# A change to a kernel

A Trainium2 kernel in Tile. Each change is traced through the code before it is run; then its result is given, and at the end why.

## The inputs

The reference program's inputs, by name, type and shape:

~~~text
L0_attn_x: float32 [16, 512, 128]
L0_attn_ln1_w: float32 [4, 128]
L0_attn_ln1_b: float32 [4, 128]
L0_attn_attn_w: float32 [4, 128, 384]
L0_attn_attn_b: float32 [4, 384]
L0_attn_aproj_w: float32 [4, 128, 128]
L0_attn_aproj_b: float32 [4, 128]
L0_attn_ln2_w: float32 [4, 128]
L0_attn_ln2_b: float32 [4, 128]
L0_attn_fc_w: float32 [4, 128, 512]
L0_attn_fc_b: float32 [4, 512]
L0_attn_mproj_w: float32 [4, 512, 128]
L0_attn_mproj_b: float32 [4, 128]
L0_ffn_router_w: float32 [8, 128]
L0_ffn_w_gate: float32 [8, 128, 256]
L0_ffn_w_up: float32 [8, 128, 256]
L0_ffn_w_down: float32 [8, 256, 128]
L1_attn_W_qkv: float32 [128, 3072]
L1_attn_W_out: float32 [1024, 128]
L1_ffn_router_weight: float32 [32, 128]
L1_ffn_router_bias: float32 [32]
L1_ffn_gate_w: float32 [32, 64, 128]
L1_ffn_up_w: float32 [32, 64, 128]
L1_ffn_down_w: float32 [32, 128, 64]
L1_ffn_shared_gate_w: float32 [128, 128]
L1_ffn_shared_up_w: float32 [128, 128]
L1_ffn_shared_down_w: float32 [128, 128]
~~~

## The kernel

This version passes the check below.

~~~python
import math
from contextlib import ExitStack
import numpy as np
import concourse.bass as bass
import concourse.tile as tile
from concourse import mybir
from concourse._compat import with_exitstack
F32 = mybir.dt.float32
BF16 = mybir.dt.bfloat16
AF = mybir.ActivationFunctionType
ALU = mybir.AluOpType
AX = mybir.AxisListType
P = 128
NB = 16
S = 512
NBLK = S // P
L = 4
NE0, HID0, K0 = 8, 256, 2
NE1, K1, NG, KG = 32, 4, 4, 2
NCH = 8
DH = 64
EPS = 1e-5
BIG = 1e30
MAGIC = 12582912.0
TWO_PI_BELOW = 6.283185
STEPS_M, STEPS_0, STEPS_1 = 41, 13, 21
LAG = 5
C_DHT, C_CEN, C_ID, C_TURN, C_TURN0, C_DESC, C_MEAN, C_MEAN0, C_G = 0, 128, 256, 384, 512, 640, 672, 673, 674
C_END = C_G + S
V_AB, V_FB, V_LN1W, V_LN1B, V_PB, V_LN2W, V_LN2B, V_MB, V_END = 0, 3, 7, 8, 9, 10, 11, 12, 13
W_QKV, W_PROJ, W_FC, W_MP, W_END = 0, 3, 4, 8, 12
B_Q, B_K, B_O, B_END = 0, 1, 2, 3
SWAP = [(i + 16) % 32 for i in range(32)]
@with_exitstack
def recurrent_kernel(ctx: ExitStack, tc: tile.TileContext, a, out):
    nc = tc.nc
    const = ctx.enter_context(tc.tile_pool(name="const", bufs=1))
    dram = ctx.enter_context(tc.tile_pool(name="dram", bufs=1, space=bass.MemoryType.DRAM))
    wl = ctx.enter_context(tc.tile_pool(name="wl", bufs=L))
    wf = ctx.enter_context(tc.tile_pool(name="wf", bufs=1))
    small = ctx.enter_context(tc.tile_pool(name="small", bufs=4))
    cst = const.tile([P, C_END], F32, name="cst")
    nc.sync.dma_start(cst, a["cst"])
    rw0 = const.tile([P, NE0], F32, name="rw0")
    nc.sync.dma_start(rw0, a["rw0"])
    vec = const.tile([P, L, V_END], F32, name="vec")
    nc.sync.dma_start(vec, a["vec"])
    lw = []
    for l in range(L):
        t = wl.tile([P, W_END, P], F32, tag="lw", name=f"lw{l}")
        nc.sync.dma_start(t, a["lw"][l])
        lw.append(t)
    rw1 = const.tile([P, NE1], F32, name="rw1")
    nc.sync.dma_start(rw1, a["rw1"])
    rb1 = const.tile([P, NE1], F32, name="rb1")
    nc.sync.dma_start(rb1, a["rb1"])
    msk = const.tile([P, 2 * P], F32, name="msk")
    nc.sync.dma_start(msk, a["msk"])
    idb = const.tile([P, P], BF16, name="idb")
    nc.sync.dma_start(idb, a["idb"])
    sel0 = const.tile([3 * NE0, NE0 * P], BF16, name="sel0")
    nc.sync.dma_start(sel0, a["sel0"])
    sel1 = const.tile([3 * NE1, NE1 * DH], BF16, name="sel1")
    nc.sync.dma_start(sel1, a["sel"])
    dht = cst[:, C_DHT : C_DHT + P]
    centre = cst[:, C_CEN : C_CEN + P]
    ident = cst[:, C_ID : C_ID + P]
    mean_col = cst[:, C_MEAN : C_MEAN + 1]
    basis = cst[:, C_TURN : C_TURN + P]
    basis0 = cst[:, C_TURN0 : C_TURN0 + P]
    mean_col0 = cst[:, C_MEAN0 : C_MEAN0 + 1]
    filt = cst[:, C_G : C_G + S]
    def desc(n):
        return cst[:, C_DESC + 32 - n : C_DESC + 32]
    nhalf = const.tile([P, NBLK], F32, name="nhalf")
    nc.gpsimd.memset(nhalf, -0.5)
    x1, xn1, g1 = (
        [dram.tile([P, S], F32, name=f"{n}_{b}", tag=f"{n}_{b}") for b in range(NB)] for n in ("x1", "xn1", "g1")
    )
    bias = const.tile([P, L, 10], F32, name="bias")
    turned = const.tile([P, L, 2], F32, name="turned")
    def fold(l, pa, pc, pool):
        w, v = lw[l], vec[:, l, :]
        pb = pa(f"pb{l}")
        for j in range(3):
            nc.tensor.matmul(
                pb[:, j : j + 1], lhsT=w[:, W_QKV + j, :], rhs=v[:, V_LN1B : V_LN1B + 1], start=True, stop=True
            )
        for j in range(4):
            nc.tensor.matmul(
                pb[:, 3 + j : 4 + j], lhsT=w[:, W_FC + j, :], rhs=v[:, V_LN2B : V_LN2B + 1], start=True, stop=True
            )
        for j, c in enumerate((V_PB, V_MB)):
            nc.tensor.matmul(pb[:, 8 + j : 9 + j], lhsT=basis, rhs=v[:, c : c + 1], start=True, stop=True)
        nc.vector.tensor_add(bias[:, l, :7], pb[:, :7], v[:, V_AB : V_AB + 7])
        nc.vector.tensor_copy(turned[:, l, :], pb[:, 8:10])
        nc.vector.tensor_scalar(bias[:, l, 7:], bias[:, l, :3], 1.0 / (2.0 * math.pi), 0.25, ALU.mult, ALU.add)
        for first, n, c in ((W_QKV, 3, V_LN1W), (W_FC, 4, V_LN2W)):
            blk = w[:, first : first + n, :]
            nc.vector.tensor_scalar_mul(blk, blk, v[:, c : c + 1])
            pw = pc(f"pw{l}{n}")
            nc.tensor.matmul(pw[:, : n * P], lhsT=basis0, rhs=blk.rearrange("p j m -> p (j m)"), start=True, stop=True)
            nc.vector.tensor_copy(blk.rearrange("p j m -> p (j m)"), pw[:, : n * P])
        tr = pool.tile([P, 5, P], F32, tag="wt", name=f"wt{l}")
        trf = tr.rearrange("p j m -> p (j m)")
        pt = pa(f"pt{l}")
        nc.tensor.matmul(pt[:, :P], lhsT=w[:, W_PROJ, :], rhs=dht, start=True, stop=True)
        nc.scalar.copy(trf[:, :P], pt[:, :P])
        pt = pc(f"pm{l}")
        for j in range(4):
            nc.tensor.transpose(pt[:, j * P : (j + 1) * P], w[:, W_MP + j, :], ident)
        nc.scalar.copy(trf[:, P:], pt)
        for j0, n, first in ((0, 1, W_PROJ), (1, 4, W_MP)):
            pt = pa(f"pu{l}{n}")
            for j in range(n):
                nc.tensor.matmul(pt[:, j * P : (j + 1) * P], lhsT=tr[:, j0 + j, :], rhs=basis, start=True, stop=True)
            nc.vector.tensor_copy(w[:, first : first + n, :].rearrange("p j m -> p (j m)"), pt[:, : n * P])
    def norm(src, dst, sq, bank, name, xs=None):
        if xs is not None:
            xc = bank(f"xc_{name}")
            nc.tensor.matmul(xc, lhsT=centre, rhs=src, start=True, stop=True)
            nc.scalar.activation(sq, xc, AF.Square)
            nc.scalar.copy(xs, xc)
        else:
            nc.scalar.activation(sq, src, AF.Square)
        pv = bank(f"pv_{name}")
        for k in range(NBLK):
            nc.tensor.matmul(
                pv[:, k : k + 1],
                lhsT=sq[:, k * P : (k + 1) * P],
                rhs=mean_col if xs is not None else mean_col0,
                start=True,
                stop=True,
            )
        yield
        ve = small.tile([P, NBLK], F32, tag="ve", name=f"ve_{name}")
        nc.vector.tensor_scalar_add(ve, pv[:, :NBLK], EPS)
        rs = small.tile([P, NBLK], F32, tag="rs", name=f"rs_{name}")
        nc.gpsimd.tensor_tensor(rs, in0=ve, in1=nhalf, op=ALU.pow)
        bc = bank(f"bc_{name}")
        for k in range(NBLK):
            nc.tensor.matmul(
                bc[:, k * P : (k + 1) * P],
                lhsT=rs[:, k : k + 1].to_broadcast([P, P]),
                rhs=ident,
                start=True,
                stop=True,
            )
        nc.vector.tensor_mul(dst, bc, src if xs is None else xs)
        yield
    def first_max(dst, work, ng, n, name):
        m = small.tile([P, ng], F32, tag="tkm", name=f"m_{name}")
        nc.vector.tensor_reduce(m, work, axis=AX.X, op=ALU.max)
        c = small.tile([P, ng, n], F32, tag="tkc", name=f"c_{name}")
        nc.vector.tensor_tensor(c, work, m.unsqueeze(2).to_broadcast([P, ng, n]), op=ALU.is_equal)
        nc.vector.tensor_tensor(c, c, desc(n).unsqueeze(1).to_broadcast([P, ng, n]), op=ALU.mult)
        cm = small.tile([P, ng], F32, tag="tkn", name=f"cm_{name}")
        nc.vector.tensor_reduce(cm, c, axis=AX.X, op=ALU.max)
        nc.vector.tensor_tensor(dst, c, cm.unsqueeze(2).to_broadcast([P, ng, n]), op=ALU.is_equal)
        return m
    def drop(work, oh):
        nc.vector.scalar_tensor_tensor(work, in0=oh, scalar=-3.0e38, in1=work, op0=ALU.mult, op1=ALU.add)
    def top_k(mask, work, ng, n, k, name):
        first_max(mask, work, ng, n, f"{name}0")
        last = mask
        for i in range(1, k):
            drop(work, last)
            last = small.tile([P, ng, n], F32, tag="tko", name=f"oh_{name}{i}")
            first_max(last, work, ng, n, f"{name}{i}")
            nc.vector.tensor_add(mask, mask, last)
    def to_rows(gates, n, pool, bank, tag, name):
        parts = small.tile([P, NBLK, 3, n], BF16, tag=f"gp{n}", name=f"gp_{name}", bufs=2)
        nc.vector.tensor_copy(parts[:, :, 0, :], gates)
        nc.vector.tensor_sub(gates, gates, parts[:, :, 0, :])
        nc.vector.tensor_copy(parts[:, :, 1, :], gates)
        nc.vector.tensor_sub(parts[:, :, 2, :], gates, parts[:, :, 1, :])
        gt = pool.tile([3 * n, S], BF16, tag=tag, name=f"gt_{name}", bufs=2)
        pg = bank(f"pt_{name}", BF16)
        for k in range(NBLK):
            nc.tensor.transpose(
                pg[: 3 * n, k * P : (k + 1) * P], parts[:, k, :, :].rearrange("p c e -> p (c e)"), idb
            )
        nc.scalar.copy(gt, pg[: 3 * n, :])
        return gt
    def ffn0(b, pool, ps, given):
        name = f"e{b}"
        x = pool.tile([P, S], F32, tag="x", name=f"x_{name}", bufs=2)
        nc.sync.dma_start(x, a["xT"][:, b * S : (b + 1) * S])
        xn = pool.tile([P, S], F32, tag="xn", name=f"xn_{name}", bufs=2)
        sq = pool.tile([P, S], F32, tag="h", name=f"sq_{name}", bufs=3)
        xs = pool.tile([P, S], F32, tag="h", name=f"xs_{name}", bufs=3)
        yield from norm(x, xn, sq, ps["b"], name, xs)
        pz = ps["b"](f"pz_{name}")
        nc.tensor.matmul(pz, lhsT=basis, rhs=xn, start=True, stop=True)
        z = pool.tile([P, S], F32, tag="z", name=f"z_{name}", bufs=4)
        nc.scalar.copy(z, pz)
        given[b] = [z, None]
        pl = ps["b"](f"pl_{name}")
        for k in range(NBLK):
            nc.tensor.matmul(
                pl[:, k * NE0 : (k + 1) * NE0], lhsT=xn[:, k * P : (k + 1) * P], rhs=rw0, start=True, stop=True
            )
        plv = pl[:, : NBLK * NE0].rearrange("p (k e) -> p k e", e=NE0)
        work = small.tile([P, NBLK, NE0], F32, tag="wk0", name=f"wk_{name}", bufs=1)
        nc.vector.tensor_copy(work, plv)
        sg = small.tile([P, NBLK, NE0], F32, tag="sg0", name=f"sg_{name}", bufs=1)
        nc.scalar.activation(sg, work, AF.Sigmoid)
        mask = small.tile([P, NBLK, NE0], F32, tag="mk0", name=f"mk_{name}", bufs=1)
        top_k(mask, work, NBLK, NE0, K0, f"{name}tk")
        yield
        nc.vector.tensor_mul(sg, sg, mask)
        den = small.tile([P, NBLK], F32, tag="den", name=f"den_{name}")
        nc.vector.tensor_reduce(den, sg, axis=AX.X, op=ALU.add)
        nc.vector.tensor_scalar_add(den, den, 1e-10)
        nc.vector.reciprocal(den, den)
        nc.vector.tensor_tensor(sg, sg, den.unsqueeze(2).to_broadcast([P, NBLK, NE0]), op=ALU.mult)
        gt = to_rows(sg, NE0, pool, ps["b"], "gt0", name)
        yield
        acc = ps["acc"](f"acc_{name}")
        for e in range(NE0):
            w = wf.tile([P, 6, P], F32, tag="ew0", name=f"w_{name}{e}", bufs=3)
            nc.sync.dma_start(w, a["ew0"][e])
            gb = ps["b"](f"gb_{name}{e}")
            nc.tensor.matmul(gb, lhsT=sel0[:, e * P : (e + 1) * P], rhs=gt, start=True, stop=True)
            xg = pool.tile([P, S], F32, tag="xg", name=f"xg_{name}{e}", bufs=2)
            nc.vector.tensor_mul(xg, gb, xn)
            for c in range(HID0 // P):
                pg = ps["g"](f"pg_{name}{e}{c}")
                nc.tensor.matmul(pg, lhsT=w[:, c, :], rhs=xn, start=True, stop=True)
                pu = ps["u"](f"pu_{name}{e}{c}")
                nc.tensor.matmul(pu, lhsT=w[:, 2 + c, :], rhs=xg, start=True, stop=True)
                h = pool.tile([P, S], F32, tag="h", name=f"h_{name}{e}{c}", bufs=3)
                nc.scalar.activation(h, pg, AF.Silu)
                nc.vector.tensor_mul(h, pu, h)
                nc.tensor.matmul(
                    acc,
                    lhsT=w[:, 4 + c, :],
                    rhs=h,
                    start=(e == 0 and c == 0),
                    stop=(e == NE0 - 1 and c == HID0 // P - 1),
                )
            yield
        g0 = pool.tile([P, S], F32, tag="g0", name=f"g0_{name}", bufs=3)
        nc.scalar.activation(g0, acc, AF.Silu)
        given[b][1] = g0
        yield
    def route1(xn, pool, bank, name):
        pl = bank(f"pl_{name}")
        for k in range(NBLK):
            nc.tensor.matmul(
                pl[:, k * NE1 : (k + 1) * NE1], lhsT=xn[:, k * P : (k + 1) * P], rhs=rw1, start=True, stop=True
            )
        shape = [P, NBLK, NE1]
        sc = small.tile(shape, F32, tag="sc1", name=f"sc_{name}", bufs=1)
        nc.scalar.activation(sc, pl[:, : NBLK * NE1].rearrange("p (k e) -> p k e", e=NE1), AF.Sigmoid)
        sfc = small.tile(shape, F32, tag="sf1", name=f"sfc_{name}", bufs=1)
        nc.vector.tensor_tensor(sfc, sc, rb1.unsqueeze(1).to_broadcast(shape), op=ALU.add)
        gv = sfc.rearrange("p k (g i) -> p (k g) i", g=NG)
        n8 = NE1 // NG
        oh = small.tile([P, NBLK * NG, n8], F32, tag="oh1", name=f"oh_{name}", bufs=1)
        m1 = first_max(oh, gv, NBLK * NG, n8, f"{name}ga")
        rest = small.tile([P, NBLK * NG, n8], F32, tag="re1", name=f"re_{name}", bufs=1)
        nc.vector.scalar_tensor_tensor(rest, in0=oh, scalar=-3.0e38, in1=gv, op0=ALU.mult, op1=ALU.add)
        gs = small.tile([P, NBLK, NG], F32, tag="gs1", name=f"gs_{name}", bufs=1)
        gsf = gs.rearrange("p k g -> p (k g)")
        nc.vector.tensor_reduce(gsf, rest, axis=AX.X, op=ALU.max)
        nc.vector.tensor_add(gsf, gsf, m1)
        yield
        gm = small.tile([P, NBLK, NG], F32, tag="gm1", name=f"gm_{name}", bufs=1)
        top_k(gm, gs, NBLK, NG, KG, f"{name}gb")
        nc.vector.tensor_tensor(
            gv, gv, gm.rearrange("p k g -> p (k g)").unsqueeze(2).to_broadcast([P, NBLK * NG, n8]), op=ALU.mult
        )
        mask = small.tile(shape, F32, tag="mk1", name=f"mk_{name}", bufs=1)
        top_k(mask, sfc, NBLK, NE1, K1, f"{name}ge")
        nc.vector.tensor_mul(sc, sc, mask)
        den = small.tile([P, NBLK], F32, tag="den", name=f"den_{name}")
        nc.vector.tensor_reduce(den, sc, axis=AX.X, op=ALU.add)
        nc.vector.tensor_scalar_add(den, den, 1e-20)
        nc.vector.reciprocal(den, den)
        nc.vector.tensor_scalar_mul(den, den, 2.5)
        nc.vector.tensor_tensor(sc, sc, den.unsqueeze(2).to_broadcast(shape), op=ALU.mult)
        gt = to_rows(sc, NE1, pool, bank, "gt1", name)
        yield
        return gt
    def ffn1(b, pool, ps):
        name = f"m{b}"
        x = pool.tile([P, S], F32, tag="x", name=f"x_{name}", bufs=2)
        nc.sync.dma_start(x, x1[b])
        xn = pool.tile([P, S], F32, tag="xm", name=f"xn_{name}", bufs=2)
        sq = pool.tile([P, S], F32, tag="h", name=f"sq_{name}", bufs=3)
        xs = pool.tile([P, S], F32, tag="h", name=f"xs_{name}", bufs=3)
        yield from norm(x, xn, sq, ps["b"], name, xs)
        nc.sync.dma_start(xn1[b], xn)
        gt = yield from route1(xn, pool, ps["b"], name)
        acc = ps["acc"](f"acc_{name}")
        for c in range(NE1 // 2 + 1):
            shared = c == NE1 // 2
            w = wf.tile([P, 3, P], F32, tag="ew1", name=f"w_{name}{c}", bufs=4)
            nc.sync.dma_start(w, a["ew1"][c])
            pg = ps["g"](f"pg_{name}{c}")
            nc.tensor.matmul(pg, lhsT=w[:, 0, :], rhs=xn, start=True, stop=True)
            pu = ps["u"](f"pu_{name}{c}")
            nc.tensor.matmul(pu, lhsT=w[:, 1, :], rhs=xn, start=True, stop=True)
            h = pool.tile([P, S], F32, tag="h", name=f"h_{name}{c}", bufs=3)
            nc.scalar.activation(h, pg, AF.Silu)
            nc.vector.tensor_mul(h, pu, h)
            if not shared:
                gb = ps["b"](f"gb_{name}{c}")
                nc.tensor.matmul(gb, lhsT=sel1[:, c * P : (c + 1) * P], rhs=gt, start=True, stop=True)
                nc.vector.tensor_mul(h, gb, h)
            nc.tensor.matmul(acc, lhsT=w[:, 2, :], rhs=h, start=(c == 0), stop=shared)
            yield
        g = pool.tile([P, S], F32, tag="x", name=f"g_{name}", bufs=2)
        nc.scalar.activation(g, acc, AF.Silu)
        nc.sync.dma_start(g1[b], g)
        yield
    def mixer_layer(l, s, big, A, bank, pool, name):
        w = lw[l]
        qkv = big.rearrange("p (i c) t -> p i c t", c=4)
        sq, h, z = big[:, 1, :], big[:, 9, :], big[:, 0, :]
        yield from norm(s, h, sq, bank, f"{name}a")
        raw, turns = qkv[:, :, 0, :], qkv[:, :, 3, :]
        for i in range(3):
            pq = bank(f"pq_{name}{i}")
            nc.tensor.matmul(pq, lhsT=w[:, W_QKV + i, :], rhs=h, start=True, stop=True)
            nc.scalar.activation(qkv[:, i, 0, :], pq, AF.Identity, bias=bias[:, l, i : i + 1])
            nc.sync.dma_start(qkv[8:, i, 2, :], qkv[: P - 8, i, 0, :])
            nc.sync.dma_start(qkv[:8, i, 2, :], qkv[P - 8 :, i, 0, :])
            nc.scalar.activation(
                qkv[:, i, 3, :], pq, AF.Identity, bias=bias[:, l, 7 + i : 8 + i], scale=1.0 / (2.0 * math.pi)
            )
            nc.gpsimd.memset(qkv[:, i, 1, 0:1], 0.0)
            d = (qkv[:, i, 0, 1:S], qkv[:, i, 0, 0 : S - 1])
            nc.gpsimd.tensor_sub(qkv[:, i, 1, 1:S], *(d if i == 2 else d[::-1]))
        yield
        n = A[:, 0:3, :]
        nc.vector.tensor_scalar_add(n, turns, MAGIC)
        nc.vector.scalar_tensor_tensor(turns, in0=n, scalar=-MAGIC, in1=turns, op0=ALU.add, op1=ALU.subtract)
        for i in range(3):
            nc.scalar.activation(
                qkv[:, i, 3, :], qkv[:, i, 3, :], AF.Sin, scale=TWO_PI_BELOW if i == 1 else -TWO_PI_BELOW
            )
        yield
        q, k, vv = (qkv[:, i, :, :] for i in range(3))
        g = pool.tile([P, S], F32, tag="g", name=f"g_{name}", bufs=2)
        nc.gpsimd.tensor_mul(A[:, 3, :], q[:, 0, :], k[:, 3, :])
        for i, op in ((1, "add"), (2, "sub"), (3, "sub")):
            nc.gpsimd.tensor_mul(g, q[:, i, :], k[:, 3 - i, :])
            getattr(nc.gpsimd, f"tensor_{op}")(A[:, 3, :], A[:, 3, :], g)
        def pairs(m):
            pr = pool.tile([P, 4, S], F32, tag="pr", name=f"pr_{name}{m}", bufs=2)
            if m == 0:
                nc.vector.tensor_mul(pr, q, k)
                nc.vector.tensor_sub(pr[:, 0:2, :], pr[:, 0:2, :], pr[:, 2:4, :])
            else:
                if m == 1:
                    parts = ((slice(0, 4, 2), slice(1, 4, 2)), (slice(1, 4, 2), slice(0, 4, 2)))
                else:
                    parts = ((slice(0, 2), slice(2, 4)), (slice(2, 4), slice(0, 2)))
                for j, (i0, i1) in enumerate(parts):
                    nc.vector.tensor_mul(pr[:, 2 * j : 2 * j + 2, :], q[:, i0, :], k[:, i1, :])
                nc.vector.tensor_add(pr[:, 0:2, :], pr[:, 0:2, :], pr[:, 2:4, :])
            return pr[:, 0, :], pr[:, 1, :]
        p0, p1 = pairs(0)
        nc.vector.tensor_sub(A[:, 0, :], p0, p1)
        p0, p1 = pairs(1)
        nc.vector.tensor_add(A[:, 1, :], p0, p1)
        p0, p1 = pairs(2)
        nc.vector.tensor_sub(A[:, 2, :], p1, p0)
        nc.vector.tensor_mul(A, A, vv)
        nc.vector.tensor_add(A[:, 0:2, :], A[:, 0:2, :], A[:, 2:4, :])
        yield
        py = bank(f"py_{name}")
        for i in range(2):
            nc.tensor.matmul(py, lhsT=dht, rhs=A[:, i, :], start=(i == 0), stop=(i == 1))
        nc.vector.tensor_mul(z, py, filt)
        po = bank(f"po_{name}")
        nc.tensor.matmul(po, lhsT=w[:, W_PROJ, :], rhs=z, start=True, stop=True)
        s1 = pool.tile([P, S], F32, tag="s", name=f"s1_{name}", bufs=5)
        nc.vector.scalar_tensor_tensor(
            s1, in0=po, scalar=turned[:, l, 0:1], in1=s, op0=ALU.add, op1=ALU.add
        )
        yield
        yield from norm(s1, h, sq, bank, f"{name}b")
        hid = A
        for j in range(4):
            pf = bank(f"pf_{name}{j}")
            nc.tensor.matmul(pf, lhsT=w[:, W_FC + j, :], rhs=h, start=True, stop=True)
            nc.scalar.activation(hid[:, j, :], pf, AF.Gelu, bias=bias[:, l, 3 + j : 4 + j])
        yield
        pm = bank(f"pm_{name}")
        for j in range(4):
            nc.tensor.matmul(pm, lhsT=w[:, W_MP + j, :], rhs=hid[:, j, :], start=(j == 0), stop=(j == 3))
        s2 = pool.tile([P, S], F32, tag="s", name=f"s2_{name}", bufs=5)
        nc.vector.scalar_tensor_tensor(
            s2, in0=pm, scalar=turned[:, l, 1:2], in1=s1, op0=ALU.add, op1=ALU.add
        )
        yield
        return s2
    def mixer_stream(seqs, pool, bank, p, given):
        for b in seqs:
            name = f"f{b}"
            while b not in given:
                yield
            s = given[b][0]
            for l in range(L):
                big = pool.tile([P, 12, S], F32, tag=f"big{p}", name=f"big_{name}l{l}")
                A = pool.tile([P, 4, S], F32, tag=f"A{p}", name=f"A_{name}l{l}")
                s = yield from mixer_layer(l, s, big, A, bank, pool, f"{name}l{l}")
            while given[b][1] is None:
                yield
            x = pool.tile([P, S], F32, tag="xe", name=f"x_{name}", bufs=2)
            nc.sync.dma_start(x, a["xT"][:, b * S : (b + 1) * S])
            g0 = given[b][1]
            pn = bank(f"pn_{name}")
            nc.tensor.matmul(pn, lhsT=basis, rhs=s, start=True, stop=True)
            nc.vector.tensor_mul(g0, pn, g0)
            nc.gpsimd.tensor_add(x, x, g0)
            nc.sync.dma_start(x1[b], x)
            yield
    with (
        tc.tile_pool(name="first", bufs=1) as pool,
        tc.tile_pool(name="psum1", bufs=1, space=bass.MemoryType.PSUM) as psum,
    ):
        def banks(tag, n=1):
            return lambda name, dtype=F32: psum.tile([P, S], dtype, tag=tag, name=name, bufs=n)
        mb = [banks(f"m{p}") for p in range(2)]
        for l in range(L):
            fold(l, mb[0], mb[1], pool)
        ps = {t: banks(t, n) for t, n in (("b", 1), ("g", 2), ("u", 2), ("acc", 1))}
        given = {}
        def steps(gens):
            for g in gens:
                yield from g
        mixers = [mixer_stream(range(p, NB, 2), pool, mb[p], p, given) for p in range(2)]
        for _ in steps(ffn0(b, pool, ps, given) for b in range(2)):
            pass
        def experts():
            for b in range(2, NB + 2):
                if b < NB:
                    yield from ffn0(b, pool, ps, given)
                if b >= 4:
                    yield from ffn1(b - 4, pool, ps)
        feed, due = experts(), 0.0
        for turn in range(STEPS_M * NB // 2 + LAG):
            pair = turn // STEPS_M
            rate = ((STEPS_0 if pair < 7 else 0) + (STEPS_1 if pair else 0)) / STEPS_M
            for p in range(2):
                if 0 <= turn - p * LAG < STEPS_M * NB // 2:
                    next(mixers[p])
                due += rate
                while due >= 1.0:
                    next(feed, None)
                    due -= 1.0
        for _ in feed:
            pass
        for _ in steps(ffn1(b, pool, ps) for b in range(NB - 2, NB)):
            pass
    aw = []
    for i in range(2):
        t = wl.tile([P, NCH // 2, B_END, P], F32, tag="lw", name=f"aw{i}")
        nc.sync.dma_start(t, a["aw"][i])
        aw.append(t)
    wv = wl.tile([P, NCH * P], F32, tag="lw", name="wv")
    nc.sync.dma_start(wv, a["wv"])
    def rope(w, xn, tabs, dst, pool, ps, name):
        pa = ps["pa"](f"pa_{name}")
        nc.tensor.matmul(pa, lhsT=w, rhs=xn, start=True, stop=True)
        t = pool.tile([P, S], F32, tag="t", name=f"t_{name}", bufs=3)
        nc.vector.stream_shuffle(t, pa, SWAP)
        nc.vector.tensor_mul(dst, pa, tabs[0])
        nc.gpsimd.tensor_mul(t, t, tabs[1])
        nc.gpsimd.tensor_add(dst, dst, t)
    def values(xn, h, pool, ps, name):
        v = pool.tile([P, NBLK, S], F32, tag="v", name=f"v_{name}{h}", bufs=2)
        for i in range(NBLK):
            pv = ps["pa"](f"pv_{name}{i}{h}")
            nc.tensor.matmul(
                pv, lhsT=xn[:, i * P : (i + 1) * P], rhs=wv[:, h * S : (h + 1) * S], start=True, stop=True
            )
            nc.scalar.copy(v[:, i, :], pv)
        return v
    def attention(b, rtab, pool, ps, name):
        xn = pool.tile([P, S], F32, tag="xn", name=f"xn_{name}", bufs=3)
        nc.sync.dma_start(xn, xn1[b])
        g = pool.tile([P, S], F32, tag="g", name=f"g_{name}", bufs=3)
        nc.sync.dma_start(g, g1[b])
        x = pool.tile([P, S], F32, tag="x", name=f"x_{name}", bufs=3)
        nc.sync.dma_start(x, x1[b])
        acc = ps["acc"](f"acc_{name}")
        for c in range(NCH):
            if c % 4 == 0:
                v = values(xn, c // 4, pool, ps, name)
            w = aw[c // 4][:, c % 4, :, :]
            cn = f"{name}c{c}"
            q = pool.tile([P, S], F32, tag="q", name=f"q_{cn}", bufs=2)
            rope(w[:, B_Q, :], xn, (rtab[:, 0, :], rtab[:, 1, :]), q, pool, ps, f"{cn}q")
            k = pool.tile([P, S], F32, tag="k", name=f"k_{cn}", bufs=2)
            rope(w[:, B_K, :], xn, (rtab[:, 2, :], rtab[:, 3, :]), k, pool, ps, f"{cn}k")
            po = ps["po"](f"po_{cn}")
            for j in range(NBLK // 2):
                jn = f"{cn}j{j}"
                scs = [ps["ps"](f"sc_{jn}h{hd}") for hd in range(2)]
                pe = pool.tile([P, 2, 2, 256], F32, tag="pe", name=f"pe_{jn}", bufs=3)
                nm = small.tile([P, 2, 2], F32, tag="nm", name=f"nm_{jn}")
                sm = small.tile([P, 2, 2], F32, tag="sm", name=f"sm_{jn}")
                for i in range(2):
                    wd = 2 * j + i
                    lo = 0 if wd else P
                    for hd in range(2):
                        r = slice(hd * DH, (hd + 1) * DH)
                        nc.tensor.matmul(
                            scs[hd][:, i * 256 + lo : (i + 1) * 256],
                            lhsT=q[r, wd * P : (wd + 1) * P],
                            rhs=k[r, (wd - 1) * P + lo : (wd + 1) * P],
                            start=True,
                            stop=True,
                        )
                for hd in range(2):
                    for i in range(2):
                        lo = 0 if 2 * j + i else P
                        nc.vector.tensor_tensor_reduce(
                            pe[:, hd, i, lo:],
                            scs[hd][:, i * 256 + lo : (i + 1) * 256],
                            msk[:, lo:],
                            1.0,
                            3.0e38,
                            ALU.add,
                            ALU.min,
                            nm[:, hd, i : i + 1],
                        )
                        nc.scalar.activation(
                            pe[:, hd, i, lo:],
                            pe[:, hd, i, lo:],
                            AF.Exp,
                            bias=nm[:, hd, i : i + 1],
                            scale=-1.0,
                            accum_out=sm[:, hd, i : i + 1],
                        )
                nc.vector.reciprocal(sm, sm)
                for hd in range(2):
                    for i in range(2):
                        lo = 0 if 2 * j + i else P
                        nc.gpsimd.tensor_scalar(
                            pe[:, hd, i, lo:], pe[:, hd, i, lo:], sm[:, hd, i : i + 1], 1.0, ALU.mult, ALU.mult
                        )
                first = 1 if j == 0 else 0
                ptss = []
                for hd in range(2):
                    pt = ps["pt"](f"pt_{jn}h{hd}")
                    for t in range(first, 4):
                        nc.tensor.transpose(
                            pt[:, t * P : (t + 1) * P], pe[:, hd, t // 2, (t % 2) * P : (t % 2 + 1) * P], ident
                        )
                    pts = pool.tile([P, 4, P], F32, tag="pts", name=f"pts_{jn}h{hd}", bufs=4)
                    dst = pts.rearrange("p t k -> p (t k)")[:, first * P :]
                    if hd:
                        nc.vector.tensor_copy(dst, pt[:, first * P :])
                    else:
                        nc.scalar.copy(dst, pt[:, first * P :])
                    ptss.append(pts)
                for i in range(2):
                    wd = 2 * j + i
                    for t in range(0 if wd else 1, 2):
                        for hd in range(2):
                            nc.tensor.matmul(
                                po[hd * DH : (hd + 1) * DH, wd * P : (wd + 1) * P],
                                lhsT=v[:, wd - 1 + t, c % 4 * P + hd * DH : c % 4 * P + (hd + 1) * DH],
                                rhs=ptss[hd][:, 2 * i + t, :],
                                start=(t == 0 or wd == 0),
                                stop=(t == 1),
                            )
            oc = pool.tile([P, S], F32, tag="oc", name=f"oc_{cn}", bufs=2)
            nc.scalar.copy(oc, po)
            nc.tensor.matmul(acc, lhsT=w[:, B_O, :], rhs=oc, start=(c == 0), stop=(c == NCH - 1))
        nc.vector.tensor_mul(g, acc, g)
        nc.gpsimd.tensor_add(g, g, x)
        nc.sync.dma_start(out[:, b * S : (b + 1) * S], g)
    with (
        tc.tile_pool(name="second", bufs=1) as pool,
        tc.tile_pool(name="psum2", bufs=1, space=bass.MemoryType.PSUM) as psum,
    ):
        ps = {
            tag: (lambda name, tag=tag, n=n: psum.tile([P, S], F32, tag=tag, name=name, bufs=n))
            for tag, n in (("pa", 2), ("ps", 2), ("pt", 2), ("po", 1), ("acc", 1))
        }
        rtab = pool.tile([P, 4, S], F32, name="rtab")
        nc.scalar.dma_start(rtab, a["rope"])
        for b in range(NB):
            attention(b, rtab, pool, ps, f"a{b}")
def _constants():
    import ml_dtypes
    h, d = np.arange(P) // 8, np.arange(P) % 8
    ang = 2.0 * np.pi * (np.outer(h, h) / 16.0 + np.outer(d, d) / 8.0)
    dht = np.cos(ang) + np.sin(ang)
    ks, kh, kd = np.fft.fftfreq(S), np.fft.fftfreq(16)[h], np.fft.fftfreq(8)[d]
    km = np.sqrt(ks[None, :] ** 2 + kh[:, None] ** 2 + kd[:, None] ** 2 + 1e-10)
    real = np.cos(np.arctan(np.log(km + 1e-10)))
    lam, t = np.arange(S) / S, np.arange(S) * 0.1
    mod = np.sin(t + lam) * np.cos(t - 2.0 * lam + 0.5 * lam**2)
    filt = real * (1.0 + 0.1 * mod)[None, :] / P
    cst = np.zeros((P, C_END), np.float64)
    cst[:, C_DHT : C_DHT + P] = dht
    cst[:, C_CEN : C_CEN + P] = np.eye(P) - 1.0 / P
    cst[:, C_ID : C_ID + P] = np.eye(P)
    cst[:, C_DESC : C_DESC + 32] = np.arange(32, 0, -1)
    r = np.full(P, -1.0 / np.sqrt(P))
    r[0] += 1.0
    turn = np.eye(P) - 2.0 * np.outer(r, r) / (r @ r)
    cst[:, C_TURN : C_TURN + P] = turn
    cst[:, C_TURN0 + 1 : C_TURN0 + P] = turn[:, 1:]
    cst[:, C_MEAN] = 1.0 / P
    cst[1:, C_MEAN0] = 1.0 / P
    cst[:, C_G : C_G + S] = filt
    r = np.arange(DH) % 32
    dims = np.arange(DH) // 32 * 16 + r + np.where(r < 16, 0, 16)
    inv = 1.0 / 10000.0 ** (np.arange(0, DH, 2) / DH)
    dd = np.tile(dims, 2)
    fr = inv[dd % 32][:, None] * np.arange(S)[None, :]
    sign = np.where(dd < 32, -1.0, 1.0)[:, None]
    cos, sin = np.cos(fr), np.sin(fr) * sign
    rope = np.stack([-cos / 8.0, -sin / 8.0, cos, sin], axis=1)
    i, j = np.arange(P)[:, None], np.arange(P)[None, :]
    msk = np.hstack([np.where(j >= i, 0.0, BIG), np.where(j <= i, 0.0, BIG)])
    expert = np.arange(NE1 * DH)[None, :] // DH
    sel = np.arange(3 * NE1)[:, None] % NE1 == expert
    sel0 = np.arange(3 * NE0)[:, None] % NE0 == np.arange(NE0 * P)[None, :] // P
    return {
        "cst": cst.astype(np.float32),
        "rope": rope.astype(np.float32),
        "msk": msk.astype(np.float32),
        "idb": np.eye(P).astype(ml_dtypes.bfloat16),
        "sel": sel.astype(ml_dtypes.bfloat16),
        "sel0": sel0.astype(ml_dtypes.bfloat16),
    }
def _layout(i):
    def cols(v, n):
        return v.reshape(L, n, P).transpose(0, 2, 1)
    aw = i["L0_attn_attn_w"].reshape(L, P, 16, 3, 8).transpose(0, 1, 3, 2, 4)
    ab = i["L0_attn_attn_b"].reshape(L, 16, 3, 8).transpose(0, 2, 1, 3)
    lw = np.concatenate(
        [
            aw.reshape(L, P, 3, P),
            i["L0_attn_aproj_w"].reshape(L, P, 1, P),
            i["L0_attn_fc_w"].reshape(L, P, 4, P),
            i["L0_attn_mproj_w"].reshape(L, 4, P, P).transpose(0, 2, 1, 3),
        ],
        axis=2,
    )
    vec = np.concatenate(
        [cols(ab.reshape(L, 3 * P), 3), cols(i["L0_attn_fc_b"], 4)]
        + [
            cols(i[f"L0_attn_{n}"], 1)
            for n in ("ln1_w", "ln1_b", "aproj_b", "ln2_w", "ln2_b", "mproj_b")
        ],
        axis=2,
    ).transpose(1, 0, 2)
    wqkv = i["L1_attn_W_qkv"].reshape(P, 3, NCH, 2, 2, 2, 16)
    q, k = (wqkv[:, n].transpose(0, 1, 2, 4, 3, 5) for n in range(2))
    wo = i["L1_attn_W_out"].reshape(NCH, P, P).transpose(1, 0, 2)
    pack = np.stack([p.reshape(P, NCH, P) for p in (q, k)] + [wo], axis=2)
    pack = pack.reshape(P, 2, NCH // 2, B_END, P).transpose(1, 0, 2, 3, 4)
    gate0, up0 = (i[f"L0_ffn_w_{n}"].reshape(NE0, P, 2, P) for n in ("gate", "up"))
    down0 = i["L0_ffn_w_down"].reshape(NE0, 2, P, P).transpose(0, 2, 1, 3)
    gate1, up1 = (i[f"L1_ffn_{n}_w"].reshape(NE1 // 2, P, P).transpose(0, 2, 1) for n in ("gate", "up"))
    down1 = i["L1_ffn_down_w"].transpose(0, 2, 1).reshape(NE1 // 2, P, P)
    experts = np.stack([gate1, up1, down1], axis=2).reshape(NE1 // 2, P, 3 * P)
    shared = np.concatenate([i[f"L1_ffn_shared_{n}_w"].T for n in ("gate", "up", "down")], axis=1)[None]
    return {
        "xT": i["L0_attn_x"].reshape(NB * S, P).T,
        "lw": lw,
        "vec": vec,
        "aw": pack,
        "wv": i["L1_attn_W_qkv"][:, 2 * NCH * P :],
        "rw0": i["L0_ffn_router_w"].T,
        "ew0": np.stack([gate0, up0, down0], axis=2).reshape(NE0, P, 6 * P),
        "rw1": i["L1_ffn_router_weight"].T,
        "rb1": np.broadcast_to(i["L1_ffn_router_bias"], (P, NE1)),
        "ew1": np.concatenate([experts, shared]),
    }
def kernel(**inputs):
    import concourse.bacc as bacc
    from concourse.bass_utils import run_bass_kernel_spmd as run
    arrays = {k: np.ascontiguousarray(v) for k, v in _layout({k: np.asarray(v) for k, v in inputs.items()}).items()}
    arrays.update({k: np.ascontiguousarray(v) for k, v in _constants().items()})
    nc = bacc.Bacc("TRN2", target_bir_lowering=False, num_devices=1)
    aps = {
        k: nc.dram_tensor(f"in_{k}", v.shape, mybir.dt.from_np(v.dtype), kind="ExternalInput").ap()
        for k, v in arrays.items()
    }
    out = nc.dram_tensor("out_T", (P, NB * S), F32, kind="ExternalOutput").ap()
    with tile.TileContext(nc, schedule_with_timeline_sim=True) as tc:
        recurrent_kernel(tc, aps, out)
    r = run(nc, [{f"in_{k}": v for k, v in arrays.items()}], core_ids=[0])
    return np.ascontiguousarray(r.results[0]["out_T"].T).reshape(NB, S, P)
~~~

## The check

Each version is built for the chip and then run in the instruction-level simulator with its race detector on. The run must end, and the outputs must be finite and agree with the reference within bounds. A version can fail by a data race, a semaphore race, a deadlock, NaN or inf, wrong values, a read of memory that it has not written, or a refusal by the build. The simulator fills memory that was never written with NaN and refuses most reads of bytes that still belong to an earlier tile. Tile gives a tile its slot at its first write; tiles of one tag take their slots in the order in which the code first writes them, while other ready work may be reordered; a deadlock over slots is found when the kernel is built.

## Change 1, to the kernel above

~~~diff
--- before.py
+++ after.py
@@ -13,6 +13,7 @@
 P = 128
 NB = 16
 S = 512
+T = S // 2
 NBLK = S // P
 L = 4
 NE0, HID0, K0 = 8, 256, 2
@@ -24,7 +25,7 @@
 MAGIC = 12582912.0
 TWO_PI_BELOW = 6.283185
 STEPS_M, STEPS_0, STEPS_1 = 41, 13, 21
-LAG = 5
+LAG = 3
 C_DHT, C_CEN, C_ID, C_TURN, C_TURN0, C_DESC, C_MEAN, C_MEAN0, C_G = 0, 128, 256, 384, 512, 640, 672, 673, 674
 C_END = C_G + S
 V_AB, V_FB, V_LN1W, V_LN1B, V_PB, V_LN2W, V_LN2B, V_MB, V_END = 0, 3, 7, 8, 9, 10, 11, 12, 13
@@ -124,7 +125,8 @@
         else:
             nc.scalar.activation(sq, src, AF.Square)
         pv = bank(f"pv_{name}")
-        for k in range(NBLK):
+        n = src.shape[-1] // P
+        for k in range(n):
             nc.tensor.matmul(
                 pv[:, k : k + 1],
                 lhsT=sq[:, k * P : (k + 1) * P],
@@ -134,11 +136,11 @@
             )
         yield
         ve = small.tile([P, NBLK], F32, tag="ve", name=f"ve_{name}")
-        nc.vector.tensor_scalar_add(ve, pv[:, :NBLK], EPS)
+        nc.vector.tensor_scalar_add(ve[:, :n], pv[:, :n], EPS)
         rs = small.tile([P, NBLK], F32, tag="rs", name=f"rs_{name}")
-        nc.gpsimd.tensor_tensor(rs, in0=ve, in1=nhalf, op=ALU.pow)
+        nc.gpsimd.tensor_tensor(rs[:, :n], in0=ve[:, :n], in1=nhalf[:, :n], op=ALU.pow)
         bc = bank(f"bc_{name}")
-        for k in range(NBLK):
+        for k in range(n):
             nc.tensor.matmul(
                 bc[:, k * P : (k + 1) * P],
                 lhsT=rs[:, k : k + 1].to_broadcast([P, P]),
@@ -146,7 +148,7 @@
                 start=True,
                 stop=True,
             )
-        nc.vector.tensor_mul(dst, bc, src if xs is None else xs)
+        nc.vector.tensor_mul(dst, bc[:, : n * P], src if xs is None else xs)
         yield
     def first_max(dst, work, ng, n, name):
         m = small.tile([P, ng], F32, tag="tkm", name=f"m_{name}")
@@ -194,7 +196,8 @@
         nc.tensor.matmul(pz, lhsT=basis, rhs=xn, start=True, stop=True)
         z = pool.tile([P, S], F32, tag="z", name=f"z_{name}", bufs=4)
         nc.scalar.copy(z, pz)
-        given[b] = [z, None]
+        last = small.tile([P, L, 3], F32, tag="last", name=f"last_{name}", bufs=6)
+        given[b] = [z, None, last]
         pl = ps["b"](f"pl_{name}")
         for k in range(NBLK):
             nc.tensor.matmul(
@@ -240,7 +243,7 @@
                     stop=(e == NE0 - 1 and c == HID0 // P - 1),
                 )
             yield
-        g0 = pool.tile([P, S], F32, tag="g0", name=f"g0_{name}", bufs=3)
+        g0 = pool.tile([P, S], F32, tag="g0", name=f"g0_{name}", bufs=4)
         nc.scalar.activation(g0, acc, AF.Silu)
         given[b][1] = g0
         yield
@@ -315,14 +318,17 @@
         nc.scalar.activation(g, acc, AF.Silu)
         nc.sync.dma_start(g1[b], g)
         yield
-    def mixer_layer(l, s, big, A, bank, pool, name):
+    def mixer_layer(l, s, big, A, filt, last, bank, pool, name):
+        first, last = last
         w = lw[l]
         qkv = big.rearrange("p (i c) t -> p i c t", c=4)
         sq, h, z = big[:, 1, :], big[:, 9, :], big[:, 0, :]
         yield from norm(s, h, sq, bank, f"{name}a")
-        raw, turns = qkv[:, :, 0, :], qkv[:, :, 3, :]
+        raw, steps, turns = qkv[:, :, 0, :], qkv[:, :, 1, :], qkv[:, :, 3, :]
         for i in range(3):
-            pq = bank(f"pq_{name}{i}")
+            if i != 1:
+                bq = bank(f"pq_{name}{i}")
+            pq = bq[:, i % 2 * T : (i % 2 + 1) * T]
             nc.tensor.matmul(pq, lhsT=w[:, W_QKV + i, :], rhs=h, start=True, stop=True)
             nc.scalar.activation(qkv[:, i, 0, :], pq, AF.Identity, bias=bias[:, l, i : i + 1])
             nc.sync.dma_start(qkv[8:, i, 2, :], qkv[: P - 8, i, 0, :])
@@ -330,9 +336,16 @@
             nc.scalar.activation(
                 qkv[:, i, 3, :], pq, AF.Identity, bias=bias[:, l, 7 + i : 8 + i], scale=1.0 / (2.0 * math.pi)
             )
-            nc.gpsimd.memset(qkv[:, i, 1, 0:1], 0.0)
-            d = (qkv[:, i, 0, 1:S], qkv[:, i, 0, 0 : S - 1])
-            nc.gpsimd.tensor_sub(qkv[:, i, 1, 1:S], *(d if i == 2 else d[::-1]))
+        for i, n in ((0, 2), (2, 1)):
+            at = slice(i, i + n)
+            d = (raw[:, at, 1:T], raw[:, at, 0 : T - 1])
+            nc.gpsimd.tensor_sub(steps[:, at, 1:T], *(d if i else d[::-1]))
+            if not first:
+                d = (raw[:, at, 0:1], last[:, at].unsqueeze(2))
+                nc.gpsimd.tensor_sub(steps[:, at, 0:1], *(d if i else d[::-1]))
+        if first:
+            nc.gpsimd.memset(steps[:, :, 0:1], 0.0)
+            nc.gpsimd.tensor_copy(last.unsqueeze(2), raw[:, :, T - 1 : T])
         yield
         n = A[:, 0:3, :]
         nc.vector.tensor_scalar_add(n, turns, MAGIC)
@@ -343,13 +356,13 @@
             )
         yield
         q, k, vv = (qkv[:, i, :, :] for i in range(3))
-        g = pool.tile([P, S], F32, tag="g", name=f"g_{name}", bufs=2)
+        g = pool.tile([P, T], F32, tag="g", name=f"g_{name}", bufs=3)
         nc.gpsimd.tensor_mul(A[:, 3, :], q[:, 0, :], k[:, 3, :])
         for i, op in ((1, "add"), (2, "sub"), (3, "sub")):
             nc.gpsimd.tensor_mul(g, q[:, i, :], k[:, 3 - i, :])
             getattr(nc.gpsimd, f"tensor_{op}")(A[:, 3, :], A[:, 3, :], g)
         def pairs(m):
-            pr = pool.tile([P, 4, S], F32, tag="pr", name=f"pr_{name}{m}", bufs=2)
+            pr = pool.tile([P, 4, T], F32, tag="pr", name=f"pr_{name}{m}", bufs=4)
             if m == 0:
                 nc.vector.tensor_mul(pr, q, k)
                 nc.vector.tensor_sub(pr[:, 0:2, :], pr[:, 0:2, :], pr[:, 2:4, :])
@@ -371,13 +384,13 @@
         nc.vector.tensor_mul(A, A, vv)
         nc.vector.tensor_add(A[:, 0:2, :], A[:, 0:2, :], A[:, 2:4, :])
         yield
-        py = bank(f"py_{name}")
+        py = bank(f"py_{name}")[:, :T]
         for i in range(2):
             nc.tensor.matmul(py, lhsT=dht, rhs=A[:, i, :], start=(i == 0), stop=(i == 1))
         nc.vector.tensor_mul(z, py, filt)
-        po = bank(f"po_{name}")
+        po = bank(f"po_{name}")[:, :T]
         nc.tensor.matmul(po, lhsT=w[:, W_PROJ, :], rhs=z, start=True, stop=True)
-        s1 = pool.tile([P, S], F32, tag="s", name=f"s1_{name}", bufs=5)
+        s1 = pool.tile([P, T], F32, tag="s", name=f"s1_{name}", bufs=9)
         nc.vector.scalar_tensor_tensor(
             s1, in0=po, scalar=turned[:, l, 0:1], in1=s, op0=ALU.add, op1=ALU.add
         )
@@ -385,55 +398,61 @@
         yield from norm(s1, h, sq, bank, f"{name}b")
         hid = A
         for j in range(4):
-            pf = bank(f"pf_{name}{j}")
+            if j % 2 == 0:
+                bf = bank(f"pf_{name}{j}")
+            pf = bf[:, j % 2 * T : (j % 2 + 1) * T]
             nc.tensor.matmul(pf, lhsT=w[:, W_FC + j, :], rhs=h, start=True, stop=True)
             nc.scalar.activation(hid[:, j, :], pf, AF.Gelu, bias=bias[:, l, 3 + j : 4 + j])
         yield
-        pm = bank(f"pm_{name}")
+        pm = bank(f"pm_{name}")[:, :T]
         for j in range(4):
             nc.tensor.matmul(pm, lhsT=w[:, W_MP + j, :], rhs=hid[:, j, :], start=(j == 0), stop=(j == 3))
-        s2 = pool.tile([P, S], F32, tag="s", name=f"s2_{name}", bufs=5)
+        s2 = pool.tile([P, T], F32, tag="s", name=f"s2_{name}", bufs=9)
         nc.vector.scalar_tensor_tensor(
             s2, in0=pm, scalar=turned[:, l, 1:2], in1=s1, op0=ALU.add, op1=ALU.add
         )
         yield
         return s2
-    def mixer_stream(seqs, pool, bank, p, given):
+    def mixer_stream(seqs, half, pool, bank, p, given):
+        at = slice(half * T, (half + 1) * T)
         for b in seqs:
-            name = f"f{b}"
+            name = f"f{b}h{half}"
             while b not in given:
                 yield
-            s = given[b][0]
+            z, _, last = given[b]
+            s = z[:, at]
             for l in range(L):
-                big = pool.tile([P, 12, S], F32, tag=f"big{p}", name=f"big_{name}l{l}")
-                A = pool.tile([P, 4, S], F32, tag=f"A{p}", name=f"A_{name}l{l}")
-                s = yield from mixer_layer(l, s, big, A, bank, pool, f"{name}l{l}")
+                big = pool.tile([P, 12, T], F32, tag=f"big{p}", name=f"big_{name}l{l}")
+                A = pool.tile([P, 4, T], F32, tag=f"A{p}", name=f"A_{name}l{l}")
+                s = yield from mixer_layer(
+                    l, s, big, A, filt[:, at], (half == 0, last[:, l, :]), bank, pool, f"{name}l{l}"
+                )
             while given[b][1] is None:
                 yield
-            x = pool.tile([P, S], F32, tag="xe", name=f"x_{name}", bufs=2)
-            nc.sync.dma_start(x, a["xT"][:, b * S : (b + 1) * S])
-            g0 = given[b][1]
-            pn = bank(f"pn_{name}")
+            x = pool.tile([P, T], F32, tag="xe", name=f"x_{name}", bufs=4)
+            nc.sync.dma_start(x, a["xT"][:, b * S + half * T : b * S + (half + 1) * T])
+            g0 = given[b][1][:, at]
+            pn = bank(f"pn_{name}")[:, :T]
             nc.tensor.matmul(pn, lhsT=basis, rhs=s, start=True, stop=True)
             nc.vector.tensor_mul(g0, pn, g0)
             nc.gpsimd.tensor_add(x, x, g0)
-            nc.sync.dma_start(x1[b], x)
+            nc.sync.dma_start(x1[b][:, at], x)
             yield
     with (
         tc.tile_pool(name="first", bufs=1) as pool,
         tc.tile_pool(name="psum1", bufs=1, space=bass.MemoryType.PSUM) as psum,
     ):
-        def banks(tag, n=1):
-            return lambda name, dtype=F32: psum.tile([P, S], dtype, tag=tag, name=name, bufs=n)
-        mb = [banks(f"m{p}") for p in range(2)]
+        def banks(tag, n=1, width=S):
+            return lambda name, dtype=F32: psum.tile([P, S], dtype, tag=tag, name=name, bufs=n)[:, :width]
+        ps = {t: banks(t, n) for t, n in (("b", 1), ("g", 1), ("u", 1), ("acc", 1))}
+        mb = [banks(f"m{p}") for p in range(4)]
         for l in range(L):
-            fold(l, mb[0], mb[1], pool)
-        ps = {t: banks(t, n) for t, n in (("b", 1), ("g", 2), ("u", 2), ("acc", 1))}
+            fold(l, ps["g"], ps["u"], pool)
         given = {}
         def steps(gens):
             for g in gens:
                 yield from g
-        mixers = [mixer_stream(range(p, NB, 2), pool, mb[p], p, given) for p in range(2)]
+        mixers = [mixer_stream(range(p % 2, NB, 2), p // 2, pool, mb[p], p, given) for p in range(4)]
         for _ in steps(ffn0(b, pool, ps, given) for b in range(2)):
             pass
         def experts():
@@ -443,10 +462,10 @@
                 if b >= 4:
                     yield from ffn1(b - 4, pool, ps)
         feed, due = experts(), 0.0
-        for turn in range(STEPS_M * NB // 2 + LAG):
+        for turn in range(STEPS_M * NB // 2 + 3 * LAG):
             pair = turn // STEPS_M
-            rate = ((STEPS_0 if pair < 7 else 0) + (STEPS_1 if pair else 0)) / STEPS_M
-            for p in range(2):
+            rate = ((STEPS_0 if pair < 7 else 0) + (STEPS_1 if pair else 0)) / (2 * STEPS_M)
+            for p in range(4):
                 if 0 <= turn - p * LAG < STEPS_M * NB // 2:
                     next(mixers[p])
                 due += rate
~~~

### Trace

1. Hunks in order.
 - `T = 256` is added, and `LAG` goes from 5 to 3.
 - `norm` loops over `n = src.shape[-1] // P` and slices `ve`, `rs`, `nhalf` and `bc` to it.
 - `ffn0` adds a tile `last` [P,4,3] (pool `small`, 6 buffers) as the third entry of `given[b]`; `g0` goes from 3 to 4 buffers.
 - `mixer_layer` takes `filt` and `last`, pairs half-width products in one PSUM bank (`bq`, `bf`), and rebuilds the differences into `steps`.
 - `g`, `pr`, `s1`, `s2` and `xe` become T wide with more buffers.
 - `mixer_stream` takes `half` and slices `z`, `g0` and `x1[b]` by `at`, and `xT` by `b * S + half * T : b * S + (half + 1) * T`.
 - PSUM tags become b, g, u, acc, m0..m3; `fold` uses g and u; four mixers are driven.

2. Does halving the sequence keep the arithmetic? `centre`, `basis`, `dht` and the weights act along partitions, and the roll DMAs move 8 partitions. `filt` varies along t and is passed as `filt[:, at]`. Only the difference couples columns. Old: previous minus current for i = 0 and 1, current minus previous for i = 2, zero at column 0. New: `(0, 2)` covers 0 and 1 with `d[::-1]`, and `(2, 1)` covers 2 with `d`. Half 1 takes column 0 from `last`; half 0 has `memset(steps[:, :, 0:1], 0.0)`. Half 0 stores `raw[:, :, T - 1 : T]`, global column 255, which is what half 1 subtracts at column 256. The values agree.

3. Is an operand overwritten early? `h` is `big[:, 9, :]`, which is also `steps` for i = 2, and `sq` is `big[:, 1, :]`, which is `steps` for i = 0. All three `pq` matmuls reading `h` now precede every subtraction in code order, so Tile holds the writes behind the reads. Every column of `steps` is written: 1..255 by the main subtraction, 0 by the memset or by `last`. The Pool shapes match, [P,2,255], [P,1,255], [P,n,1] and [P,3,1], all in SBUF. These Pool operands keep each core on its own partitions.

4. Is `last` written before it is read? Count the yields of a layer: norm 2, qkv 1, sine 1, products 1, s1 1, norm 2, hidden 1, s2 1, which is 10. Four layers and the tail make 41. Mixer p handles half `p // 2` and parity `p % 2`, starting at turn 3p. Half 0 of sequence 0 stores layer l at turn 10l+2; half 1 (p = 2) reads it at turn 10l+8. For odd sequences it is 10l+5 and 10l+11. Every layer writes its own three columns, so the read follows the write in the trace and Tile adds the wait. With 6 buffers, sequence 6 would reuse sequence 0's slot three pairs later, long after its last read.

5. Do the turns cover the work? 8 sequences of 41 steps are 328 calls per mixer. Mixer 3 runs turns 9 to 336, and the loop has 328+9 = 337 turns. An extra wait yield would lose a step, so `given` is checked. Pair 0 feeds 4·13/82 per turn, 26 steps in all, and `ffn0` has 2+1+1+8+1 = 13 yields, so sequences 2 and 3 are given by about turn 41; their `z` entries come far earlier, and `g0` is asked for only at a sequence's end. `ffn1` has 2+2+17+1 = 22 yields against the constant 21, so the feed falls 2 steps behind per pair. Worst case: `given[15][1]` needs 14·13 + 11·22 = 424 steps, and 26+6·68 = 434 exist by the end of pair 6. No wait yield occurs.

6. Could `ffn1` load `x1[b]` before the second half is stored? Half 1 of sequence 0 stores at turn 40+6 = 46, and of sequence 1 at turn 49. In pair 1 the feed gives 68/41 = 1.659 steps per turn from turn 41. Steps 1 to 13 belong to `ffn0(4)`; the 14th opens `ffn1(0)`. Turns 41 to 48 give 13.27 steps, so the load is traced in turn 49, after 46. `ffn1(1)` opens at step 49, about turn 70. Later pairs start later still, because the feed lags. The last, `ffn1(14)` and `ffn1(15)`, are traced after the loop. Tile orders the whole-tile load behind both half stores.

7. Are the slot counts enough in trace order?
 - `g0`: sequence 4's is written at feed step 13 of pair 1, turn 48, and reuses sequence 0's slot, last read at turn 46. Sequence 5's comes at step 48, about turn 69, after turn 49. The margin grows later.
 - `z`: sequence 4's is written about turn 42 or 43, long after sequence 0's last use (half 1's `s1`, turn 11).
 - `s`: at a write each mixer holds at most one old tile plus the new one; eight are written per 10 turns, each lives at most about 6, and there are 9 slots.
 - `pr`, `g`, `xe`: created and consumed inside one step.
 No tile waits on a reader that comes after it in the code.

8. PSUM. Tags b, g, u, acc, m0..m3 are one bank each, 8 in all. In `pq` the i = 1 matmul writes columns 256..511 of the bank that ScalarE reads at 0..255. By the Trainium skill's PSUM page, two engines on one bank and quadrant collide even at disjoint columns. Both views belong to one tile `bq`, and Tile serializes same-bank pairs of different engines within a tensor. The second `start=True` clears bits, not data, and the first half takes no further accumulation, so its value stands. `pf` behaves the same. `py` and `pm` are the only group open in their banks while they accumulate.

9. `fold` over g and u: `pb` is read by the `bias` and `turned` writes before `pt` takes tag g; `pw` is copied before the next u tile. `banks` returns `[:, :width]` with width S, still a full view, including the BF16 one in `to_rows`.

10. `norm`: for T wide, n = 2; `ve[:, :2]` and `rs[:, :2]` are written and only `rs[:, k]`, k < 2, is read. `bc[:, :256]` is all written. For `ffn0` and `ffn1`, n = 4 as before.

11. SBUF, per partition with the first pool open. const about 12,928; `wl` 24,576; `wf` 15,360; `small` about 10,240 plus `last` 6·64 = 384. First pool: wt 2,560, x 4,096, xn 4,096, h 6,144, z 8,192, gt0 2,048, xg 4,096, g0 8,192, xm 4,096, gt1 2,048, big 49,152, A 16,384, g 3,072, pr 16,384, s 9,216, xe 4,096, which is 143,872. Total about 207,360, against about 208 KiB by the Trainium skill's SBUF page. The net growth is only 384 bytes (+2,048 g0, −1,024 g, −1,024 s, +384). It fits.

12. Weighing. No fault was found. The riskiest new access is half 1's read of `last[:, at]`, closed by the store `nc.gpsimd.tensor_copy(last.unsqueeze(2), raw[:, :, T - 1 : T])` six turns earlier; next is the `x1[b]` load in turn 49 against the store in turn 46. Residual risk is the tight SBUF total and the shared banks. The forecast is a pass.

Verdict before the run: it passes the check (chance of passing: 87 in 100).

### Result

The version passed the check.

## Why change 1 passed

A near version deadlocked:

~~~text
DeadlockException: Deadlock detected!
Tile aw0_23179 (needed by I-23180, InstDMACopy from kernel.py::482) is waiting for a slot of tag 'lw' of pool 'wl' (bufs=4); all of that tag's slots are held by lw0_75, lw1_77, lw2_79, lw3_81.
Tile w_m14_5258 (needed by I-5259, InstDMACopy from kernel.py::303) is waiting for a slot of tag 'ew1' of pool 'wf' (bufs=4); all of that tag's slots are held by w_m10_5094, w_m11_5139, w_m12_5162, w_m13_5213.
Tile g0_e5_4846 (needed by I-4847, InstActivation from kernel.py::247) is waiting for a slot of tag 'g0' of pool 'first' (bufs=3); all of that tag's slots are held by g0_e2_1717, g0_e3_2813, g0_e4_3385.
[cut]
~~~

From that version to this one:

~~~diff
--- before.py
+++ after.py
@@ -197,5 +197,5 @@
         z = pool.tile([P, S], F32, tag="z", name=f"z_{name}", bufs=4)
         nc.scalar.copy(z, pz)
-        last = small.tile([P, L, 3], F32, tag="last", name=f"last_{name}")
+        last = small.tile([P, L, 3], F32, tag="last", name=f"last_{name}", bufs=6)
         given[b] = [z, None, last]
         pl = ps["b"](f"pl_{name}")
@@ -244,5 +244,5 @@
                 )
             yield
-        g0 = pool.tile([P, S], F32, tag="g0", name=f"g0_{name}", bufs=3)
+        g0 = pool.tile([P, S], F32, tag="g0", name=f"g0_{name}", bufs=4)
         nc.scalar.activation(g0, acc, AF.Silu)
         given[b][1] = g0
~~~

The place that could most easily break is slot reuse of `g0`. Splitting each sequence over two mixers delays its last reader: half 1 of sequence 2 reads `g0_e2` at turn 41+46 = 87, half 0 at 81. `g0_e5` is written at feed step 13+22+13 = 48, about turn 69. With `bufs=4` it reuses `g0_e1`, last read at turn 49.

The near run has `bufs=3`; its message says `g0_e5` waits while `g0_e2`, `g0_e3` and `g0_e4` hold the slots. A late reader alone is not fatal: `g0_e3` got its slot although its write (turn 40) precedes the half 1 read of `g0_e0` (turn 46).

The likely closing link: without `g0_e5` the single `acc` bank stays held, so `ffn1(1)` stalls (`w_m14` waits) and its final `g` of tag `x` is not written. `x_e6` follows in tag `x`, so `ve_e6` is blocked. Feed step 72, in turn 84, puts `ve_e6` just before mixer 2's last `ve`, which that mixer needs to reach its read of `g0_e2`. The cut message prints no `ve` line.

The rule is the stated one: first writes within a tag follow code order. The original kernel survived with three because its one reader of `g0_e2` came at turn 81, before `ve_e6`.

On a chip. No chip run of this version is shown, and a pass in the simulator leaves that open.

The trace in hindsight. Step 7 decided it: "sequence 4's is written at feed step 13 of pair 1, turn 48", after the read at turn 46, and sequence 5's about turn 69 after turn 49; both recount. Step 12 ranked the `last` read and the `x1[b]` load as riskiest, while the near run broke on `g0`, which step 7 had closed.

Step 11 was a sum with an estimated `small` pool; the build accepting the kernel settles the fit. The pass also settles the shared banks of step 8 for the simulator only. Whether `last` needs six buffers by itself was not run: sequence 4 first writes it in pair 2, after sequence 0's last read.

To carry over. When work on a tile is split into staggered streams, recount the turn of its last reader against the write that reuses its slot, and look for shared tags such as `ve` whose first-write order lies between the two.
